# A change to a kernel

A Trainium2 kernel in raw Bass for eight cores. Each change is traced through the code before it is run; then its result is given, and at the end why.

## The inputs

The reference program's inputs, by name, type and shape, before any split over the cores:

~~~text
x: float32 [32, 128, 160]
ctx_2048: float32 [32, 128, 256]
L0_xattn_a1_wq: float32 [160, 1280]
L0_xattn_a1_wk: float32 [160, 1280]
L0_xattn_a1_wv: float32 [160, 1280]
L0_xattn_a1_wo: float32 [1280, 160]
L0_xattn_a1_bo: float32 [160]
L0_xattn_a2_wq: float32 [160, 1280]
L0_xattn_a2_wk: float32 [256, 1280]
L0_xattn_a2_wv: float32 [256, 1280]
L0_xattn_a2_wo: float32 [1280, 160]
L0_xattn_a2_bo: float32 [160]
L0_xattn_ff_w1: float32 [160, 1280]
L0_xattn_ff_b1: float32 [1280]
L0_xattn_ff_w2: float32 [640, 160]
L0_xattn_ff_b2: float32 [160]
L0_xattn_ln1_g: float32 [160]
L0_xattn_ln1_b: float32 [160]
L0_xattn_ln2_g: float32 [160]
L0_xattn_ln2_b: float32 [160]
L0_xattn_ln3_g: float32 [160]
L0_xattn_ln3_b: float32 [160]
L1_xattn_Wq: float32 [160, 160]
L1_xattn_Wk: float32 [160, 256]
L1_xattn_Wv: float32 [160, 256]
L1_xattn_Wk_ip: float32 [160, 256]
L1_xattn_Wv_ip: float32 [160, 256]
L1_xattn_Wo: float32 [160, 160]
L1_xattn_bo: float32 [160]
~~~

## The kernel

This version passes the check below. Parts that the changes do not touch are left out, as marked.

~~~python
from contextlib import ExitStack
import concourse.bass as bass
from concourse import mybir
F32 = mybir.dt.float32
F32R = mybir.dt.float32r
ACT = mybir.ActivationFunctionType
ALU = mybir.AluOpType
AX = mybir.AxisListType
CORES = 8
P = 128
B, N, C = 32 // CORES, 128, 160
T = B * N
CR = C - P
CTX = 256
KC = CTX // P
# ... lines 16 to 18 left out
FF = 4 * C
FT = FF // P
EPS = 1e-5
SCALE = float(DH) ** -0.5
VCH = 512
VCHUNKS = -(-INNER // VCH)
# ... lines 25 to 28 left out
QH = 32 // D1
Q1 = H1 // QH
W1 = B * Q1
SEGS = [(0, TEXT), (TEXT, N)]
GROUP_W = 2
OGROUPS = -(-Q1 // GROUP_W)
LAG_T, LAG_O = 3, 4
STEPS = PAIRS + LAG_O
UNITS = 2 * PAIRS
CTX_AT = 3
K_AHEAD = 2
V_LATE = {(0, 1): (0, 0), (0, 2): (0, 1), (0, 4): (1, 0), (0, 5): (1, 1), (0, 7): (2, 0), (0, 8): (2, 1), (1, 8): (2, 0), (1, 9): (2, 1)}
# ... lines 41 to 51 stand in the diff
def weight_chunks():
    order = [("k1", 0, 256), ("q1", 0, 256), ("v1", 0, 512), ("k1", 256, HALF), ("q1", 256, HALF), ("v1", 512, 1024),
             ("k1", HALF, INNER), ("q1", HALF, INNER), ("v1", 1024, INNER)]
    for name in ("k2", "v2", "q2", "w1"):
        order += [(name, 0, HALF), (name, HALF, INNER)]
# ... lines 57 to 62 left out
EARLY = 12
# ... lines 64 to 68 left out
CHUNKS_A_STEP = 2
# ... lines 70 to 72 left out
HT = T // 2
KEYS_AT = {(0, FT - 2): (2,), (0, FT - 1): (3,), (1, 0): (4,)}
# ... lines 75 to 92 left out
A_AT, B_AT = places(bank_tiles("q", "gate")), places(bank_tiles("k", "value"))
def v_slot(a, c):
    return (a + c) % 2
def build(nc, x_d, ctx_d, weights_d, rests_d, wo1, wo2, w2, b1_cols, rows, l1_kv, l1_wq, l1_wo, ident_d, mask_d, spread_d, out_d):
    es = ExitStack()
    with es:
        def sb(name, shape, dt=F32):
            return es.enter_context(nc.sbuf_tensor(name, shape, dt))
        def sem(name):
            return es.enter_context(nc.semaphore(name))
# ... lines 103 to 118 left out
        ident = sb("ident", [P, P])
        mask = sb("mask", [P, QH + 2 + Q1 * 32])
        spread = sb("spread", [P, OGROUPS, P])
# ... lines 122 to 124 left out
        head_mask, seg_mask, sum_cols = mask[:, 0:QH], mask[:, QH:QH + 2], mask[:, QH + 2:QH + 2 + Q1 * 32]
# ... lines 126 to 133 left out
        V = sb("V", [P, 2, B, VCH])
        prob = sb("prob", [P, 2, 2, T])
        pT = sb("pT", [P, 2, T])
        oT = sb("oT", [P, T])
# ... lines 138 to 140 left out
        nmx = sb("nmx", [P, 2, 2, B])
        den = sb("den", [P, 2, 2, B])
# ... lines 143 to 147 left out
        v_flat = V[:, :, :, :].rearrange("p a b n -> p (a b n)")
        hT = v_flat[:, 0:FT * T].rearrange("p (t n) -> p t n", t=FT)
        c_hi, c_lo = c_all[:, 0, :, :], c_all[:, 1, :, :]
        v_end = 2 * B * VCH
        gl = pT
        wo = [strA[:, :].rearrange("p (t n) -> p t n", n=C), strB[:, :].rearrange("p (t n) -> p t n", n=C)]
        kv_w0 = strA[:, FT * C:FT * C + 4 * C]
        kv_w = [t.rearrange("p (s n) -> p s n", s=2) for t in (kv_w0, kv_w1[:, :])]
        UNIT = Q1 * P
        kv_raw = [t[:, :, :].rearrange("p k n -> p (k n)")[:, UNIT:UNIT + 2 * C] for t in (qT, kT)]
        kv_raw += [v_flat[:, v_end - (i + 1) * 2 * C:v_end - i * 2 * C] for i in range(2)]
        assert max(B * VCH + UNIT, FT * T) <= v_end - 2 * 2 * C and UNIT + 2 * C <= 2 * T
        q_stack = [t.rearrange("p (g s d) -> p g s d", g=Q1, s=4) for t in
                   (strB[:, 2 * C:2 * C + UNIT], strB[:, 2 * C + UNIT:2 * C + 2 * UNIT], v_flat[:, B * VCH:B * VCH + UNIT],
                    staging[:, 2 * T:2 * T + UNIT])]
        k_stack = [t[:, :, :].rearrange("p k n -> p (k n)")[:, 0:UNIT].rearrange("p (g s d) -> p g s d", g=Q1, s=4)
                   for t in (qT, kT)]
        c_text, c_ip = (staging[:, i * KC * T:(i + 1) * KC * T].rearrange("p (k b n) -> p k b n", k=KC, b=B) for i in range(2))
        kT1 = staging[:, 2 * KC * T:2 * KC * T + W1 * N]
        wo3_at = 2 * KC * T + W1 * N
        wo3 = staging[:, wo3_at:wo3_at + OGROUPS * C].rearrange("p (k n) -> p k n", n=C)
        vx = [vz[:, i * H1 * 32:(i + 1) * H1 * 32] for i in range(2)]
        kbd = [split[name][i][:, k * T:(k + 1) * T] for name in ("k1", "v1") for i in range(2) for k in range(2)]
        qT1 = c_all[:, :, :, :].rearrange("p s k n -> p (s k) n")
        prob1 = prob[:, :, :, :].rearrange("p a h (q n) -> p (a h) q n", q=QH)
        wq_main = strB[:, 0:C]
        assert 2 * T + UNIT <= 2 * KC * T
# ... lines 175 to 196 stand in the diff
            sem(n) for n in ("ident_in", "ln1_in", "ln1_full", "rows_in", "const_in", "ctx_in", "wA_in", "wB_in", "kv1_in", "stored"))
        x_in = [sem(f"x_in{i}") for i in range(2)]
        stage_in = [sem(f"stage_in{i}") for i in range(SLOTS)]
        hi_done = [sem(f"hi_done{i}") for i in range(SLOTS)]
        lo_done = [sem(f"lo_done{i}") for i in range(SLOTS)]
        pool_const = sem("pool_const")
        stats_done, mv_ready, var_eps, rstd_ready, centred, scaled, ext_ready, nT_full, nhi_done, nlo_done, n_ready = (
            sem(n) for n in ("stats_done", "mv_ready", "var_eps", "rstd_ready", "centred", "scaled", "ext_ready", "nT_full",
                             "nhi_done", "nlo_done", "n_ready"))
        cT_full, chi_done, c_ready, cm_ready = (
            sem(n) for n in ("cT_full", "chi_done", "c_ready", "cm_ready"))
        a_full, b_full, a_done, b_done = (sem(n) for n in ("a_full", "b_full", "a_done", "b_done"))
        s_full, m_done, e_done, r_done, norm_done, t_full, t_done, o_full, o_done = (
            sem(n) for n in ("s_full", "m_done", "e_done", "r_done", "norm_done", "t_full", "t_done", "o_full", "o_done"))
        y_full, x_done, xb_ready = sem("y_full"), sem("x_done"), sem("xb_ready")
        xT_full, xT_done, khi_done, k_split, kT_full, kT1_done, kbd_done, v1_done = (
            sem(n) for n in ("xT_full", "xT_done", "khi_done", "k_split", "kT_full", "kT1_done", "kbd_done", "v1_done"))
        q_full, qhi_done, q_split, qT_full, qT1_done = (
            sem(n) for n in ("q_full", "qhi_done", "q_split", "qT_full", "qT1_done"))
# ... lines 216 to 221 stand in the diff
            name, part, c0, c1 = CHUNKS[i]
            k = i % SLOTS
            return staging[0:3 * CR if part == "rest" else P, k * HALF:k * HALF + c1 - c0]
        def hi_part(i):
            name, part, c0, c1 = CHUNKS[i]
# ... lines 227 to 237 left out
        def _(sp_eng):
# ... lines 239 to 258 left out
            sp_eng.dma_start(row[:, :, :], rows[2:10].unsqueeze(0).broadcast_to([P, 8, C])).then_inc(rows_in, 16)
            for i in range(LAYER_1, len(CHUNKS)):
                load(i)
                if i == CONST_AT:
                    sp_eng.dma_start(mask[:, :], mask_d).then_inc(const_in, 16)
                    sp_eng.dma_start(spread[:, :, :], spread_d).then_inc(const_in, 16)
# ... lines 265 to 269 left out
            sp_eng.dma_start(wo[0][:, 0:FT, :], w2.rearrange("(t p) n -> p t n", p=P)).then_inc(wA_in, 16)
# ... lines 271 to 273 left out
            sp_eng.dma_start(wo3, l1_wo.rearrange("k p n -> p k n")).then_inc(wo3_in, 16)
# ... lines 275 to 277 left out
            for b in range(B):
                sp_eng.wait_ge(x3_done, b + 1)
# ... lines 280 to 282 left out
        def _(pool):
# ... lines 284 to 297 left out
            def root(k):
                n, b0, b1 = PARTS[k]
                pool.wait_ge(mv_ready, B * n + b1)
                pool.tensor_tensor(rstd[:, 0, b0:b1], mv[:, b0:b1, 1], eps_t[:, b0:b1], ALU.add).then_inc(var_eps, 1)
                pool.wait_ge(var_eps, k + 1)
                pool.tensor_tensor(rstd[:, 1, b0:b1], rstd[:, 0, b0:b1], minus_half[:, b0:b1], ALU.pow).then_inc(rstd_ready, 1)
            def residual(f):
# ... lines 305 to 310 left out
                pool.tensor_tensor(xb[:, :, :], xc[:, :, :],
                                   row[:, 4 + f, :].unsqueeze(1).broadcast_to([P, B, C]), ALU.add).then_inc(xb_ready, 1)
            def normalise(u):
                for hh in range(2):
                    pool.wait_ge(r_done, 2 * u + hh + 1)
                    v = prob[:, u % 2, hh, :].rearrange("p (b n) -> p b n", b=B)
                    pool.tensor_tensor(v, v, rden[:, u % 2, hh, :].unsqueeze(2).broadcast_to([P, B, N]),
                                       ALU.mult).then_inc(norm_done, 1)
# ... lines 319 to 350 left out
            def key_halves(b):
                if b % 2 == 0:
                    pool.wait_ge(a_done, A_AT["kv", b] + 1)
                else:
                    pool.wait_ge(b_done, B_AT["kv", b] + 1)
                if b >= K_STACKS:
                    pool.wait_ge(kT_full, (Q1 * (b - K_STACKS + 1) - 1) // QGROUP + 1)
                k = kv_raw[b][:, 0:C].rearrange("p (g d) -> p g d", g=Q1).unsqueeze(2).broadcast_to([P, Q1, 2, 32])
                stack = k_stack[b % K_STACKS]
                pool.tensor_tensor(stack[:, :, 0:4:2, :].bitcast(F32R), k,
                                   zero.unsqueeze(2).unsqueeze(3).broadcast_to([P, Q1, 2, 32]), ALU.add).then_inc(khi_done, 1)
                pool.wait_ge(khi_done, b + 1)
                pool.tensor_tensor(stack[:, :, 1:4:2, :], k, stack[:, :, 0:4:2, :], ALU.subtract).then_inc(k_split, 1)
            def value_parts(b):
                pool.wait_ge(vx_zero, 1)
                if b >= 2:
                    pool.wait_ge(av1_full, Q1 * (b - 1))
                for first in range(GROUP_W):
                    count = len(range(first, Q1, GROUP_W))
                    v = kv_raw[b][:, C:2 * C].rearrange("p (g h d) -> p g h d", h=QH, d=D1)[:, first::GROUP_W]
                    for sg in range(2):
                        to = vx[b % 2].rearrange("p (g h r) -> p g h r", h=QH, r=32)[:, first::GROUP_W]
                        r0 = (2 * first + sg) * D1
                        last = pool.tensor_tensor(to[:, :, :, r0:r0 + D1], v,
                                                  seg_mask[:, sg:sg + 1].unsqueeze(2).unsqueeze(3).broadcast_to([P, count, QH, D1]),
                                                  ALU.mult)
                last.then_inc(v1_done, 1)
            def block_keys(w):
                pool.wait_ge(kT1_done, w // QGROUP + 1)
                if w >= KBD_SLOTS:
                    pool.wait_ge(s1_full, w - KBD_SLOTS + 1)
                pool.tensor_tensor(kbd[w % KBD_SLOTS].rearrange("p (h n) -> p h n", h=QH),
                                   kT1[:, w * N:(w + 1) * N].unsqueeze(1).broadcast_to([P, QH, N]),
                                   head_mask.unsqueeze(2).broadcast_to([P, QH, N]), ALU.mult).then_inc(kbd_done, 1)
# ... lines 385 to 390 left out
                key_halves(b)
            pool.wait_ge(const_in, 16 * 3)
            for w in range(KBD_SLOTS):
                block_keys(w)
                if w == 1:
# ... lines 396 to 405 stand in the diff
                act.wait_ge(stage_in[i % SLOTS], 16 * (i // SLOTS + 1))
                nc.scalar.activation(hi_part(i), slot(i), ACT.Copy).then_inc(hi_done[i % SLOTS], 1)
            def norm_halves(k):
                n, b0, b1 = PARTS[k]
                t = slice(b0 * N, b1 * N)
                act.wait_ge(nT_full, 2 * k + 1)
                nc.scalar.activation(n_hi[:, t], norm_banks[k][0][:, t], ACT.Copy).then_inc(nhi_done, 1)
                act.wait_ge(nT_full, 2 * k + 2)
                nc.scalar.activation(n_rest[0:3 * CR, t], norm_banks[k][1][0:3 * CR, t], ACT.Copy).then_inc(nhi_done, 1)
            def v_copy_a(a, c, j):
                n = min(VCH, INNER - c * VCH)
                act.wait_ge(a_full, A_AT["v", a, c, j] + 1)
                nc.scalar.activation(V[:, v_slot(a, c), 2 * j, 0:n], pA[:, 0:n], ACT.Copy).then_inc(a_done, 1)
            def q_copy(a, p):
                act.wait_ge(a_full, A_AT["q", a, p] + 1)
                if a * PAIRS + p >= 2:
                    act.wait_ge(s_full, 2 * (a * PAIRS + p - 1))
                nc.scalar.activation(qT[:, p % 2, :], pA[:, :], ACT.Copy, scale=SCALE).then_inc(a_done, 1)
            def t_copies(a, p):
                u = a * PAIRS + p
                for hh in range(2):
# ... lines 427 to 431 left out
                    nc.scalar.activation(pT[:, hh, :], pT_[:, :], ACT.Copy).then_inc(t_done, 1)
            def exps(a, p):
                u = a * PAIRS + p
                for hh in range(2):
# ... lines 436 to 438 left out
                    for b in range(B):
                        last = nc.scalar.activation(prob[:, u % 2, hh, b * N:(b + 1) * N], pS[hh][:, b * N:(b + 1) * N],
# ... lines 441 to 443 left out
            def kv_copy(b):
                if b % 2 == 0:
                    act.wait_ge(a_full, A_AT["kv", b] + 1)
                else:
                    act.wait_ge(b_full, B_AT["kv", b] + 1)
                bank = (pA, pB)[b % 2]
                nc.scalar.activation(kv_raw[b][:, 0:C], bank[:, 0:C], ACT.Copy, scale=SCALE1)
                nc.scalar.activation(kv_raw[b][:, C:2 * C], bank[:, C:2 * C],
                                     ACT.Copy).then_inc((a_done, b_done)[b % 2], 1)
            nc.scalar.dma_start(ident[:, :], ident_d).then_inc(ident_in, 16)
            nc.scalar.dma_start(ln1[:, :], rows[0:2].rearrange("r c -> (r c)").unsqueeze(0)).then_inc(ln1_in, 16)
# ... lines 455 to 463 left out
            for a in range(2):
                if a == 1:
                    for c, j in ((0, 0), (0, 1), (1, 0), (1, 1)):
# ... lines 467 to 469 left out
                        act.wait_ge(b_full, B_AT["v", 1, c, j] + 1)
                        nc.scalar.activation(V[:, v_slot(1, c), 2 * j + 1, :], pB[:, :], ACT.Copy).then_inc(b_done, 1)
                for s in range(STEPS):
# ... lines 473 to 477 left out
                    if a == 0 and s == CTX_AT:
                        for kc in range(KC):
                            act.wait_ge(cT_full, kc + 1)
                            nc.scalar.activation(c_hi[:, kc, :], pY[kc][:, :], ACT.Copy).then_inc(chi_done, 1)
# ... lines 482 to 487 left out
            def key_copy(j):
                act.wait_ge(kT_full, j + 1)
                nc.scalar.activation(kT1[:, j * T:(j + 1) * T], pS[j % 2][:, :], ACT.Copy).then_inc(kT1_done, 1)
            nc.scalar.activation(warm[:, 1:2], warm[:, 0:1], ACT.Gelu)
            def gate(h, t):
                k = h * FT + t
                act.wait_ge(a_full, A_AT["gate", h, t] + 1)
                if k == 0:
                    act.wait_ge(const_in, 16 * 3)
                if k >= 2:
                    act.wait_ge(b_done, B_AT["value", (k - 2) // FT, (k - 2) % FT] + 1)
                nc.scalar.activation(gl[:, k % 2, 0:HT], pA[:, 0:HT], ACT.Gelu, bias=b1c[:, FT + t:FT + t + 1]).then_inc(a_done, 1)
                for j in KEYS_AT.get((h, t), ()):
                    key_copy(j)
            def input_copies(i):
                act.wait_ge(xT_full, i + 1)
                t = slice(i * HT, (i + 1) * HT)
                nc.scalar.activation(xT[:, t], x_banks[i][:, 0:HT], ACT.Copy)
                nc.scalar.activation(xTr[:, t], x_banks[i][0:CR, HT:T], ACT.Copy).then_inc(xT_done, 1)
# ... lines 507 to 516 stand in the diff
                kv_copy(b)
            norm_halves(2)
            key_copy(0)
            for t in range(FT):
                gate(0, t)
# ... lines 522 to 524 left out
            for t in range(FT):
                gate(1, t)
                if t == 0:
                    input_copies(0)
                if t == 1:
                    for b in range(2):
                        query_high(b)
# ... lines 532 to 561 stand in the diff
                return nc.tensor.matmul(out, l, r, start=start, stop=stop, skip_group_check=True)
            waited = set()
            def weights_ready(name, cols):
                for i, (n, _, c0, c1) in enumerate(CHUNKS):
                    if n == name and c0 < cols.stop and cols.start < c1 and i not in waited:
                        waited.add(i)
                        pe.wait_ge(lo_done[i % SLOTS], i // SLOTS + 1)
            def terms(name, cols, toks, by_token):
                if name in ("k2", "v2"):
                    hi, lo = split[name]
                    pairs = [(w[:, kc, cols], c[:, kc, toks]) for kc in range(KC)
                             for w, c in ((hi, c_hi), (hi, c_lo), (lo, c_hi))]
                else:
                    hi, lo, rest = split[name]
                    pairs = [(hi[:, cols], n_hi[:, toks]), (lo[:, cols], n_hi[:, toks]), (hi[:, cols], n_lo[:, toks]),
                             (rest[:, cols], n_rest[0:3 * CR, toks])]
                return [(t, w) if by_token else (w, t) for w, t in pairs]
            def product(out, passes, norm):
                for i, (l, r) in enumerate(passes):
# ... lines 581 to 587 left out
                    last = mm(out, l, r, i == 0, i == len(passes) - 1)
                return last
            def into_a(i, name, cols, toks=slice(0, T), by_token=False, n=T, norm=None):
                weights_ready(name, cols)
                if i > 0:
                    pe.wait_ge(a_done, i)
                product(pA[:, 0:n], terms(name, cols, toks, by_token), norm).then_inc(a_full, 1)
            def into_b(i, name, cols, toks=slice(0, T), by_token=False, n=T, norm=None):
                weights_ready(name, cols)
                if i > 0:
                    pe.wait_ge(b_done, i)
                product(pB[:, 0:n], terms(name, cols, toks, by_token), norm).then_inc(b_full, 1)
# ... lines 600 to 627 left out
            def scores(a, p):
                u = a * PAIRS + p
                pe.wait_ge(a_done, A_AT["q", a, p] + 1)
                pe.wait_ge(b_done, B_AT["k", a, p] + 1)
# ... lines 632 to 640 left out
            def weigh(a, p):
# ... lines 642 to 645 left out
                pe.wait_ge(a_done, A_AT["v", a, p // 4, 1] + 1)
                pe.wait_ge(b_done, B_AT["v", a, p // 4, 1] + 1)
# ... lines 648 to 666 left out
            def keys_values(b, kc):
# ... lines 668 to 671 left out
                bank, done, full, at = (pA, a_done, a_full, A_AT) if b % 2 == 0 else (pB, b_done, b_full, B_AT)
                if kc == 0:
                    pe.wait_ge(done, at["kv", b])
# ... lines 675 to 678 left out
            def key_transposes(j):
# ... lines 680 to 683 left out
                pe.wait_ge(k_split, (QGROUP * j + QGROUP - 1) // Q1 + 1)
# ... lines 685 to 690 left out
            for i in range(WARM_UP):
                nc.tensor.transpose(pS0[:, 0:P], ident[:, :], ident[:, :])
                if i == ROW_AT:
                    pe.wait_ge(pool_const, 4)
                    pe.wait_ge(ln1_in, 16)
                    mm(pS1[:, 0:2 * C], ones[:, :], ln1[:, :], True, True).then_inc(ln1_full, 1)
# ... lines 697 to 741 left out
            def feed_forward(h, t):
                toks = slice(h * HT, (h + 1) * HT)
                if t < FT:
                    into_a(A_AT["gate", h, t], "w1", slice(FF + t * P, FF + (t + 1) * P), toks, n=HT,
                           norm=2 + h if t == 0 else None)
                    into_b(B_AT["value", h, t], "w1", slice(t * P, (t + 1) * P), toks, n=HT)
                for j in KEYS_AT.get((h, t), ()):
                    key_transposes(j)
                if t >= 1:
                    pe.wait_ge(b_done, B_AT["value", h, t - 1] + 1)
                    pe.wait_ge(n_ready, len(PARTS))
                    for b in range(2 * h, 2 * h + 2):
                        last = mm(yout(b), hT[:, t - 1, b * N:(b + 1) * N], wo[0][:, t - 1, :],
                                  t == 1 and b % 2 == 0, t == FT)
                    if t == FT:
# ... lines 757 to 764 stand in the diff
                    last = nc.tensor.transpose(x_banks[i][0:CR, (2 + k) * N:(3 + k) * N], xc[:, 2 * i + k, P:C], ident[:, :])
                last.then_inc(xT_full, 1)
            def queries(b):
                if b % 2 == 0:
                    pe.wait_ge(xT_done, b // 2 + 1)
                if b == 0:
                    pe.wait_ge(kT1_done, GROUPS)
                    pe.wait_ge(wB_in, 16 * 3)
                t = slice(b * N, (b + 1) * N)
# ... lines 774 to 783 stand in the diff
                    last = nc.tensor.transpose(qT_at[j][:, k * N:(k + 1) * N], q_stack[b][:, g, :, :].rearrange("p s d -> p (s d)"),
# ... lines 785 to 798 stand in the diff
            norm_transposes(2)
            key_transposes(0)
            for t in range(FT + 1):
                feed_forward(0, t)
# ... lines 803 to 805 left out
            for t in range(FT):
                feed_forward(1, t)
# ... lines 808 to 812 left out
                if t == 2:
                    query_transposes(0)
                if t == 3:
                    for w in range(2):
# ... lines 817 to 883 stand in the diff
                dve.wait_ge(hi_done[i % SLOTS], i // SLOTS + 1)
                lo, raw, hi = lo_operands(i)
                nc.vector.tensor_tensor(lo, raw, hi, ALU.subtract).then_inc(lo_done[i % SLOTS], 1)
            def high(i):
                dve.wait_ge(stage_in[i % SLOTS], 16 * (i // SLOTS + 1))
                if CHUNKS[i][0] == "w1" and CHUNKS[i - 1][0] != "w1":
                    dve.wait_ge(a_full, A_AT["q", 0, PAIRS - 1] + 1)
# ... lines 891 to 900 left out
            def norm_row(i):
                return pS1[:, i * C:(i + 1) * C] if i < 2 else row[:, i - 2, :]
            def norm_centre(k):
                n, b0, b1 = PARTS[k]
                for b in range(b0, b1):
                    dve.wait_ge(mv_ready, B * n + b + 1)
                    nc.vector.scalar_tensor_tensor(out=n_ext[:, b, 0:C], in0=xc[:, b, :], scalar=mv[:, b, 0:1],
                                                   in1=norm_row(2 * n), op0=ALU.subtract, op1=ALU.mult).then_inc(centred, 1)
            def norm_scale(k):
                n, b0, b1 = PARTS[k]
                dve.wait_ge(rstd_ready, k + 1)
                for b in range(b0, b1):
                    dve.wait_ge(centred, B * n + b + 1)
                    nc.vector.scalar_tensor_tensor(out=n_ext[:, b, 0:C], in0=n_ext[:, b, 0:C], scalar=rstd[:, 1, b:b + 1],
                                                   in1=norm_row(2 * n + 1), op0=ALU.mult, op1=ALU.add).then_inc(scaled, 1)
                    if b % 2 == 1:
                        dve.wait_ge(scaled, B * n + b + 1)
                        nc.vector.tensor_copy(n_ext[:, b - 1:b + 1, C:C + 2 * CR].rearrange("p b (s c) -> p b s c", s=2),
                                              n_ext[:, b - 1:b + 1, P:C].unsqueeze(2).broadcast_to([P, 2, 2, CR])).then_inc(
# ... lines 920 to 929 left out
            def v_copy_b(a, c, j):
                n = min(VCH, INNER - c * VCH)
                dve.wait_ge(b_full, B_AT["v", a, c, j] + 1)
                nc.vector.tensor_copy(V[:, v_slot(a, c), 2 * j + 1, 0:n], pB[:, 0:n]).then_inc(b_done, 1)
            def v_copies(a, c, j):
                n = min(VCH, INNER - c * VCH)
                dve.wait_ge(a_full, A_AT["v", a, c, j] + 1)
                nc.vector.tensor_copy(V[:, v_slot(a, c), 2 * j, 0:n], pA[:, 0:n]).then_inc(a_done, 1)
                v_copy_b(a, c, j)
            def k_copy(a, p):
                dve.wait_ge(b_full, B_AT["k", a, p] + 1)
                if a * PAIRS + p >= 2:
                    dve.wait_ge(s_full, 2 * (a * PAIRS + p - 1))
                nc.vector.tensor_copy(kT[:, p % 2, :], pB[:, :]).then_inc(b_done, 1)
# ... lines 944 to 949 left out
            def reciprocals(a, p):
                u = a * PAIRS + p
                for hh in range(2):
# ... lines 953 to 955 left out
                    nc.vector.reciprocal(rden[:, u % 2, hh, :], den[:, u % 2, hh, :]).then_inc(r_done, 1)
            def t_copy(a, p, hh):
# ... lines 958 to 961 left out
                nc.vector.tensor_copy(pT[:, hh, :], pT_[:, :]).then_inc(t_done, 1)
            def o_copy(a, p):
                dve.wait_ge(o_full, a * PAIRS + p + 1)
                nc.vector.tensor_copy(oT[:, :], pO[:, :]).then_inc(o_done, 1)
# ... lines 966 to 983 left out
            def split_chunks(s):
                first = EARLY + (s - 1) * CHUNKS_A_STEP
# ... lines 986 to 1029 left out
            def hidden(h, t):
                k = h * FT + t
                dve.wait_ge(b_full, B_AT["value", h, t] + 1)
                dve.wait_ge(a_done, A_AT["gate", h, t] + 1)
                nc.vector.scalar_tensor_tensor(out=hT[:, t, h * HT:(h + 1) * HT], in0=pB[:, 0:HT], scalar=b1c[:, t:t + 1],
                                               in1=gl[:, k % 2, 0:HT], op0=ALU.add, op1=ALU.mult).then_inc(b_done, 1)
            def query_lows(b):
                dve.wait_ge(qhi_done, 2 * (b // 2) + 2 if b >= 2 else b + 1)
# ... lines 1038 to 1074 stand in the diff
                nc.vector.tensor_tensor(xc[:, b, :], y1, xb[:, b, :], ALU.add).then_inc(x3_done, 1)
            dve.wait_ge(const_in, 16 * 3)
            for t in range(FT):
                hidden(0, t)
                if t == 0:
                    norm_lows(3)
            add_residual(2, [0])
            for t in range(FT):
                hidden(1, t)
# ... lines 1084 to 1107 stand in the diff
    from concourse.bass_utils import run_bass_kernel_spmd as run
    def f(name):
        return np.asarray(inputs[name])
    a = {"x": f("x"), "ctx": f("ctx_2048"), "wo1": f("L0_xattn_a1_wo"), "wo2": f("L0_xattn_a2_wo"), "w2": f("L0_xattn_ff_w2"),
         "b1_cols": f("L0_xattn_ff_b1").reshape(2 * FT, P).T}
# ... lines 1113 to 1121 left out
    kv = [np.concatenate([f(f"L1_xattn_Wk{s}").T, f(f"L1_xattn_Wv{s}").T], axis=1).reshape(KC, P, 2 * C) for s in ("", "_ip")]
    a["l1_kv"] = np.concatenate(kv, axis=2)
    a["l1_wq"] = f("L1_xattn_Wq").T
    heads_wo = f("L1_xattn_Wo").T.reshape(Q1, QH, D1, C)
    wo3 = np.zeros((OGROUPS, QH, GROUP_W, 2, D1, C), np.float32)
    for g in range(Q1):
        wo3[g // GROUP_W, :, g % GROUP_W] = heads_wo[g][:, None]
    a["l1_wo"] = wo3.reshape(OGROUPS, P, C)
    heads = np.arange(P)[:, None] % 32 // D1 == np.arange(QH)[None, :]
    text = np.arange(P)[:, None] < TEXT
    sums = np.zeros((P, Q1, 32), bool)
    sums[:, 0, 2 * Q1:] = True
    spread = np.zeros((QH, 32, OGROUPS, QH, GROUP_W, 2, D1), np.float32)
    for g in range(Q1):
        for sg in range(2):
            sums[:, g, 2 * g + sg] = (text if sg == 0 else ~text)[:, 0]
            for h in range(QH):
                spread[h, 2 * g + sg, g // GROUP_W, h, g % GROUP_W, sg] = 1.0
    a["mask"] = np.concatenate([heads, text, ~text, sums.reshape(P, Q1 * 32)], axis=1).astype(np.float32)
    a["spread"] = spread.reshape(P, OGROUPS, P)
# ... lines 1142 to 1155 left out
~~~

## The check

Each version is built for the chip and then run in the instruction-level simulator with its race detector on. The run must end, and the outputs must be finite and agree with the reference within bounds. A version can fail by a data race, a semaphore race, a deadlock, NaN or inf, wrong values, a read of memory that it has not written, or a refusal by the build. The simulator fills memory that was never written with NaN and refuses most reads of bytes that still belong to an earlier tile.

## Change 1, to the kernel above

~~~diff
--- before.py
+++ after.py
@@ -41,11 +41,12 @@
 FILL_AT = STEPS - 2
 KV_AT = {PAIRS + 2: 0, PAIRS + 3: 1}
 WARM_UP, ROW_AT = 24, 2
-LAG1_T, LAG1_V = 2, 4
+ROUNDS = W1 // 2
+LAG1_T, LAG1_V = 2, 3
+SPLIT_ROUNDS = tuple(r for r in range(ROUNDS) if (2 * r + 1) % Q1 == 0)
 QGROUP = VCH // P
 GROUPS = W1 // QGROUP
 KBD_SLOTS = 8
-QUERY_AT = {4: 2, 6: 3}
 K_STACKS = 2
 HALF = INNER // 2
 SLOTS = 8
@@ -175,22 +176,28 @@
         xT = staging[:, 0:T]
         xTr = staging[0:CR, T:2 * T]
         oT1 = v_flat[:, 0:2 * OGROUPS * N].rearrange("p (b k n) -> p b k n", b=2, k=OGROUPS)
-        rden1 = v_flat[:, 2 * OGROUPS * N:2 * OGROUPS * N + N]
-        o_raw = v_flat[:, 2 * OGROUPS * N + N:2 * OGROUPS * N + N + OGROUPS * N]
-        pA, pB, pS0, pS1, pT_, pO, pY0, pY1 = (es.enter_context(nc.psum_tensor(n, [P, 512], F32)) for n in
-                                               ("pA", "pB", "pS0", "pS1", "pT_", "pO", "pY0", "pY1"))
+        o_at, r_at = 2 * OGROUPS * N, 2 * OGROUPS * N + (OGROUPS + 1) * N
+        o_raw, sums_raw = v_flat[:, o_at:o_at + OGROUPS * N], v_flat[:, o_at + OGROUPS * N:r_at]
+        rden1, r1_raw = v_flat[:, r_at:r_at + N], v_flat[:, r_at + N:r_at + N + OGROUPS * N]
+        odd_at = B * VCH + UNIT
+        pT_pairs = [[pT[:, 0, :], pT[:, 1, :]], [oT[:, :], v_flat[:, odd_at:odd_at + T]]]
+        assert r_at + N + OGROUPS * N <= B * VCH and odd_at + T <= v_end - 2 * 2 * C
+        pAB, pS01 = (es.enter_context(nc.psum_tensor(n, [P, 1024], F32)) for n in ("pAB", "pS01"))
+        pA, pB, pS0, pS1 = (pair[:, i * 512:(i + 1) * 512] for pair in (pAB, pS01) for i in range(2))
+        pT_, pO, pY0, pY1 = (es.enter_context(nc.psum_tensor(n, [P, 512], F32)) for n in ("pT_", "pO", "pY0", "pY1"))
+        pairs = [pS01, pAB]
         pS = [pS0, pS1]
         pY = [pY0, pY1]
         norm_banks = [(pT_, pO)] * 3 + [(pY0, pY1)]
-        x_banks = [pT_, pA]
+        x_banks = [pT_, pY1]
         q_at = [pS0[:, 0:C], pS1[:, 0:C], pY1[:, 0:C], pY1[:, C:2 * C]]
         pT1 = [pT_, pY0]
-        qT_at = [pY0 if j < 2 else pB for j in range(GROUPS)]
-        y1 = pA[:, 0:C]
-        o1 = [bank[:, 0:OGROUPS * N] for bank in (pO, pY1)]
-        sums1 = [bank[:, OGROUPS * N:OGROUPS * N + N] for bank in (pO, pY1)]
-        r1 = pA[:, 0:OGROUPS * N]
+        qT_at = [pY0 if j < 2 else pY1 for j in range(GROUPS)]
+        y1 = pY1[:, 0:C]
+        o1, sums1 = pO[:, 0:OGROUPS * N], pO[:, OGROUPS * N:OGROUPS * N + N]
+        r1 = pY1[:, 0:OGROUPS * N]
         r1_last = [bank[:, 0:N] for bank in (pB, pT_, pY0)]
+        tops = [t[:, :, :, :].rearrange("p a h b -> p (a h b)").rearrange("p (s h) -> p s h", s=2) for t in (nmx, den)]
         def yout(b):
             return pY[b // 2][:, (b % 2) * C:(b % 2) * C + C]
         ident_in, ln1_in, ln1_full, rows_in, const_in, ctx_in, wA_in, wB_in, kv1_in, stored = (
@@ -216,6 +223,7 @@
         s1_full, mx1_done, sub1_done, e1_done, t1_full, t1_done, av1_full, r1_done, r1_full, o_copied, o1_done, vx_zero = (
             sem(n) for n in ("s1_full", "mx1_done", "sub1_done", "e1_done", "t1_full", "t1_done", "av1_full", "r1_done",
                              "r1_full", "o_copied", "o1_done", "vx_zero"))
+        r1_copied, last_done = sem("r1_copied"), sem("last_done")
         y1_full, x3_done, wo3_in = sem("y1_full"), sem("x3_done"), sem("wo3_in")
         block = es.enter_context(nc.Block())
         def slot(i):
@@ -396,10 +404,19 @@
                     value_parts(0)
             value_parts(1)
             residual(3)
+            def attended(b):
+                pool.wait_ge(r1_copied, b + 1)
+                if b >= 2:
+                    pool.wait_ge(y1_full, b - 1)
+                pool.tensor_tensor(oT1[:, b % 2, :, :].rearrange("p k n -> p (k n)"), o_raw, r1_raw, ALU.mult).then_inc(o1_done, 1)
             for w in range(KBD_SLOTS, W1):
                 block_keys(w)
-                if w in (Q1 + LAG1_V + KBD_SLOTS - 1, W1 - 1):
-                    value_parts(2 if w < W1 - 1 else 3)
+                if w == W1 - 5:
+                    value_parts(2)
+            attended(0)
+            value_parts(3)
+            for b in range(1, B - 1):
+                attended(b)
         @block.scalar
         def _(act):
             def high(i):
@@ -507,10 +524,10 @@
             def query_copy(j):
                 act.wait_ge(qT_full, j + 1)
                 if j >= 4:
-                    act.wait_ge(s1_full, QGROUP * (j - 3))
+                    act.wait_ge(s1_full, QGROUP)
                 nc.scalar.activation(qT1[:, j % 4, :], qT_at[j][:, :], ACT.Copy).then_inc(qT1_done, 1)
             def query_high(b):
-                act.wait_ge(q_full, b + 1)
+                act.wait_ge(q_full, b + 1 if b < 2 else B)
                 q = q_at[b].rearrange("p (g d) -> p g d", g=Q1).unsqueeze(2).broadcast_to([P, Q1, 2, 32])
                 nc.scalar.activation(q_stack[b][:, :, 0:2, :].bitcast(F32R), q, ACT.Copy).then_inc(qhi_done, 1)
             for b in range(len(KV_AT), B):
@@ -532,30 +549,47 @@
                 if t == 2:
                     query_copy(0)
             nc.scalar.activation(warm[:, 1:2], warm[:, 0:1], ACT.Exp)
-            for s in range(W1 + LAG1_V + 2):
-                w = s - LAG1_T
-                if 0 <= w < W1:
+            def turned_copies(r):
+                for i in range(2):
+                    w = 2 * r + i
                     act.wait_ge(t1_full, w + 1)
-                    if w >= 2:
-                        act.wait_ge(av1_full, w - 1)
-                    nc.scalar.activation(pT[:, w % 2, :], pT1[w % 2][:, :], ACT.Copy).then_inc(t1_done, 1)
-                w = s
-                if w < W1:
-                    act.wait_ge(sub1_done, w + 1)
-                    nc.scalar.activation(prob1[:, w % 4, :, :], prob1[:, w % 4, :, :], ACT.Exp).then_inc(e1_done, 1)
-                if s == 1:
+                    if r >= 2:
+                        act.wait_ge(av1_full, w - 3)
+                    nc.scalar.activation(pT_pairs[r % 2][i], pT1[i][:, :], ACT.Copy).then_inc(t1_done, 1)
+            def window_exps(r):
+                act.wait_ge(sub1_done, r + 1)
+                both = prob1[:, 2 * (r % 2):2 * (r % 2) + 2, :, :]
+                nc.scalar.activation(both, both, ACT.Exp).then_inc(e1_done, 1)
+            def attended_copy(b):
+                act.wait_ge(av1_full, Q1 * (b + 1))
+                if b >= 1:
+                    act.wait_ge(o1_done, b)
+                if b < B - 1:
+                    nc.scalar.activation(v_flat[:, o_at:r_at], pO[:, :], ACT.Copy).then_inc(o_copied, 1)
+                else:
+                    act.wait_ge(r1_done, B)
+                    nc.scalar.activation(o_raw, o1, ACT.Copy).then_inc(o_copied, 1)
+            def spread_copy(b):
+                act.wait_ge(r1_full, b + 1)
+                nc.scalar.activation(r1_raw, r1, ACT.Copy).then_inc(r1_copied, 1)
+            query_copy(1)
+            for r in range(ROUNDS + LAG1_V):
+                if r == 1:
                     input_copies(1)
-                if s == 3:
+                if r in (5, 8, 10):
+                    attended_copy((5, 8, 10).index(r))
+                if 0 <= r - LAG1_T < ROUNDS:
+                    turned_copies(r - LAG1_T)
+                if r == 2:
                     for b in range(2, B):
                         query_high(b)
-                if s < W1 and s % QGROUP == 1 and s // QGROUP + 1 < GROUPS:
-                    query_copy(s // QGROUP + 1)
-                b, at = divmod(s - (Q1 - 1) - LAG1_V - 1, Q1)
-                if at == 0 and 0 <= b < B:
-                    act.wait_ge(r1_done, b + 1)
-                    if b >= 1:
-                        act.wait_ge(o1_done, b)
-                    nc.scalar.activation(o_raw, o1[b % 2], ACT.Copy).then_inc(o_copied, 1)
+                if r in (6, 9, 11):
+                    spread_copy((6, 9, 11).index(r))
+                if r < ROUNDS:
+                    window_exps(r)
+                if 3 <= r < 6:
+                    query_copy(r - 1)
+            attended_copy(B - 1)
         @block.tensor
         def _(pe):
             def mm(out, l, r, start, stop):
@@ -757,8 +791,6 @@
                         last.then_inc(y_full, 1)
             def input_transposes(i):
                 pe.wait_ge(x_done, 3 + i)
-                if i == 1:
-                    pe.wait_ge(a_done, len(A_AT))
                 for k in range(2):
                     nc.tensor.transpose(x_banks[i][:, k * N:(k + 1) * N], xc[:, 2 * i + k, 0:P], ident[:, :])
                 for k in range(2):
@@ -774,10 +806,8 @@
                 mm(q_at[b], xT[:, t], wq_main, b < 3, False)
                 mm(q_at[b], xTr[:, t], rest1[:, :], False, b != 2).then_inc(q_full, 1)
             def query_transposes(j):
-                pe.wait_ge(q_split, (QGROUP * j + QGROUP - 1) // Q1 + 1)
-                if j == 2:
-                    pe.wait_ge(b_done, len(B_AT))
-                elif j > 0:
+                pe.wait_ge(q_split, (QGROUP * j + QGROUP - 1) // Q1 + 1 if j < 2 else B)
+                if j > 0:
                     pe.wait_ge(qT1_done, j)
                 for k in range(QGROUP):
                     b, g = divmod(QGROUP * j + k, Q1)
@@ -785,14 +815,67 @@
                                                ident[:, :])
                 last.then_inc(qT_full, 1)
             def window_scores(w):
+                r = w // 2
                 pe.wait_ge(kbd_done, w + 1)
                 pe.wait_ge(qT1_done, w // QGROUP + 1)
-                if w < 2:
+                if r == 0:
                     pe.wait_ge(q_split, w + 1)
+                elif r == 1:
+                    pe.wait_ge(a_done, len(A_AT))
+                    pe.wait_ge(b_done, len(B_AT))
                 else:
-                    pe.wait_ge(sub1_done, w - 1)
-                mm(pS[w % 2][:, :], qT1[:, w // QGROUP % 4, w % QGROUP * N:(w % QGROUP + 1) * N], kbd[w % KBD_SLOTS],
-                   True, True).then_inc(s1_full, 1)
+                    pe.wait_ge(sub1_done, r - 1)
+                mm(pairs[r % 2][:, w % 2 * 512:w % 2 * 512 + 512], qT1[:, w // QGROUP % 4, w % QGROUP * N:(w % QGROUP + 1) * N],
+                   kbd[w % KBD_SLOTS], True, True).then_inc(s1_full, 1)
+            def window_transposes(r):
+                pe.wait_ge(e1_done, r + 1)
+                for i in range(2):
+                    w = 2 * r + i
+                    if w == 1:
+                        pe.wait_ge(qT1_done, 2)
+                    if r >= 1:
+                        pe.wait_ge(t1_done, w - 1)
+                    for h in range(QH):
+                        last = nc.tensor.transpose(pT1[i][:, h * N:(h + 1) * N], prob1[:, w % 4, h, :], ident[:, :])
+                    last.then_inc(t1_full, 1)
+            def window_values(w):
+                b, g = divmod(w, Q1)
+                k, first = divmod(g, GROUP_W)
+                pe.wait_ge(t1_done, w + 1)
+                pe.wait_ge(v1_done, b + 1)
+                if g == 0 and b >= 1:
+                    pe.wait_ge(o_copied, b)
+                for h in range(QH):
+                    z = (g * QH + h) * 32
+                    mm(o1[32 * h:32 * h + 32, k * N:(k + 1) * N], vx[b % 2][:, z:z + 32],
+                       pT_pairs[w // 2 % 2][w % 2][:, h * N:(h + 1) * N], g == 0, first == GROUP_W - 1)
+                for h in range(QH):
+                    last = mm(sums1[32 * h:32 * h + 32, :], sum_cols[:, g * 32:g * 32 + 32],
+                              pT_pairs[w // 2 % 2][w % 2][:, h * N:(h + 1) * N], False, g == Q1 - 1)
+                last.then_inc(av1_full, 1)
+            def spread_sums(b):
+                pe.wait_ge(r1_done, b + 1)
+                if b >= 1:
+                    pe.wait_ge(x3_done, b)
+                else:
+                    pe.wait_ge(qT1_done, GROUPS)
+                for k in range(OGROUPS):
+                    if b == B - 1:
+                        mm(r1_last[k], spread[:, k, :], rden1, True, True).then_inc(r1_full, 1)
+                    else:
+                        last = mm(r1[:, k * N:(k + 1) * N], spread[:, k, :], rden1, True, True)
+                if b < B - 1:
+                    last.then_inc(r1_full, 1)
+            def y1_product(b):
+                if b == 0:
+                    pe.wait_ge(wo3_in, 16)
+                if b < B - 1:
+                    pe.wait_ge(o1_done, b + 1)
+                for k in range(OGROUPS):
+                    if b == B - 1:
+                        pe.wait_ge(last_done, k + 1)
+                    last = mm(y1, oT1[:, b % 2, k, :], wo3[:, k, :], k == 0, k == OGROUPS - 1)
+                last.then_inc(y1_full, 1)
             for b in range(len(KV_AT), B):
                 for kc in range(KC):
                     keys_values(b, kc)
@@ -817,67 +900,32 @@
                         window_scores(w)
                 if t == 4:
                     query_transposes(1)
-            for s in range(W1 + LAG1_V + 3):
-                if 2 <= s < W1:
-                    window_scores(s)
-                if 1 < s < W1 and s % QGROUP == 1 and s // QGROUP + 1 < GROUPS:
-                    query_transposes(s // QGROUP + 1)
-                if s == 0:
-                    feed_forward(1, FT)
-                if s == 2:
+            feed_forward(1, FT)
+            for r in range(1, ROUNDS + LAG1_V):
+                if r == 2:
                     input_transposes(1)
-                if s == 3:
+                if r < ROUNDS:
+                    for i in range(2):
+                        window_scores(2 * r + i)
+                if r - LAG1_V in SPLIT_ROUNDS:
+                    window_values(2 * (r - LAG1_V))
+                if 0 <= r - LAG1_T < ROUNDS:
+                    window_transposes(r - LAG1_T)
+                if r == 2:
                     for b in range(2, B):
                         queries(b)
-                w = s - LAG1_T
-                if 0 <= w < W1:
-                    pe.wait_ge(e1_done, w + 1)
-                    if w == 1:
-                        pe.wait_ge(qT1_done, 2)
-                    if w >= 2:
-                        pe.wait_ge(t1_done, w - 1)
-                    for h in range(QH):
-                        last = nc.tensor.transpose(pT1[w % 2][:, h * N:(h + 1) * N], prob1[:, w % 4, h, :], ident[:, :])
-                    last.then_inc(t1_full, 1)
-                w = s - LAG1_V
-                if 0 <= w < W1:
-                    b, g = divmod(w, Q1)
-                    k, first = divmod(g, GROUP_W)
-                    pe.wait_ge(t1_done, w + 1)
-                    pe.wait_ge(v1_done, b + 1)
-                    if g == 0:
-                        if b >= 2:
-                            pe.wait_ge(o1_done, b - 1)
-                        if b == 1:
-                            pe.wait_ge(q_split, B)
-                    for h in range(QH):
-                        z = (g * QH + h) * 32
-                        mm(o1[b % 2][32 * h:32 * h + 32, k * N:(k + 1) * N], vx[b % 2][:, z:z + 32],
-                           pT[:, w % 2, h * N:(h + 1) * N], g == 0, first == GROUP_W - 1)
-                    for h in range(QH):
-                        last = mm(sums1[b % 2][32 * h:32 * h + 32, :], sum_cols[:, g * 32:g * 32 + 32],
-                                  pT[:, w % 2, h * N:(h + 1) * N], False, g == Q1 - 1)
-                    last.then_inc(av1_full, 1)
-                b, at = divmod(s - (Q1 - 1) - LAG1_V - 1, Q1)
-                if at == 0 and 0 <= b < B:
-                    pe.wait_ge(r1_done, b + 1)
-                    if b >= 1:
-                        pe.wait_ge(x3_done, b)
-                    for k in range(OGROUPS):
-                        if b == B - 1:
-                            mm(r1_last[k], spread[:, k, :], rden1, True, True).then_inc(r1_full, 1)
-                        else:
-                            last = mm(r1[:, k * N:(k + 1) * N], spread[:, k, :], rden1, True, True)
-                    if b < B - 1:
-                        last.then_inc(r1_full, 1)
-                b, at = divmod(s - (Q1 - 1) - LAG1_V - 3, Q1)
-                if at == 0 and 0 <= b < B:
-                    if b == 0:
-                        pe.wait_ge(wo3_in, 16)
-                    for k in range(OGROUPS):
-                        pe.wait_ge(o1_done, b + 1 + (k if b == B - 1 else 0))
-                        last = mm(y1, oT1[:, b % 2, k, :], wo3[:, k, :], k == 0, k == OGROUPS - 1)
-                    last.then_inc(y1_full, 1)
+                if 3 <= r < 6:
+                    query_transposes(r - 1)
+                if r in (6, 9, 11):
+                    spread_sums((6, 9, 11).index(r))
+                if r in (7, 10):
+                    y1_product((7, 10).index(r))
+                if 0 <= r - LAG1_V < ROUNDS:
+                    for i in range(r - LAG1_V in SPLIT_ROUNDS, 2):
+                        window_values(2 * (r - LAG1_V) + i)
+            y1_product(B - 2)
+            spread_sums(B - 1)
+            y1_product(B - 1)
         @block.vector
         def _(dve):
             def low(i):
@@ -1038,37 +1086,34 @@
                 q = q_at[b].rearrange("p (g d) -> p g d", g=Q1).unsqueeze(2).broadcast_to([P, Q1, 2, 32])
                 stack = q_stack[b]
                 nc.vector.tensor_tensor(stack[:, :, 2:4, :], q, stack[:, :, 0:2, :], ALU.subtract).then_inc(q_split, 1)
-            def shift(w):
-                sc = pS[w % 2][:, :].rearrange("p (h n) -> p h n", h=QH)
-                top = nmx[:, w % 2, :, :]
-                dve.wait_ge(s1_full, w + 1)
+            def shift(r):
+                sc = pairs[r % 2][:, :].rearrange("p (h n) -> p h n", n=N)
+                to = prob1[:, 2 * (r % 2):2 * (r % 2) + 2, :, :].rearrange("p w h n -> p (w h) n")
+                top = tops[r % 2]
+                dve.wait_ge(s1_full, 2 * r + 2)
                 for sg, (s0, s1) in enumerate(SEGS):
                     nc.vector.tensor_reduce(top[:, sg, :], sc[:, :, s0:s1], AX.X, ALU.max, negate=True).then_inc(mx1_done, 1)
-                if w >= 4:
-                    dve.wait_ge(t1_full, w - 3)
+                if r >= 2:
+                    dve.wait_ge(t1_full, 2 * r - 2)
                 for sg, (s0, s1) in enumerate(SEGS):
-                    dve.wait_ge(mx1_done, 2 * w + sg + 1)
-                    last = nc.vector.tensor_tensor(prob1[:, w % 4, :, s0:s1], sc[:, :, s0:s1],
-                                                   top[:, sg, :].unsqueeze(2).broadcast_to([P, QH, s1 - s0]), ALU.add)
+                    dve.wait_ge(mx1_done, 2 * r + sg + 1)
+                    last = nc.vector.tensor_tensor(to[:, :, s0:s1], sc[:, :, s0:s1],
+                                                   top[:, sg, :].unsqueeze(2).broadcast_to([P, 2 * QH, s1 - s0]), ALU.add)
                 last.then_inc(sub1_done, 1)
             def sums_inverted(b):
-                dve.wait_ge(av1_full, Q1 * (b + 1))
+                if b < B - 1:
+                    dve.wait_ge(o_copied, b + 1)
+                else:
+                    dve.wait_ge(av1_full, W1)
                 if b >= 1:
                     dve.wait_ge(r1_full, b)
-                nc.vector.reciprocal(rden1, sums1[b % 2]).then_inc(r1_done, 1)
-            def attended(b):
-                dve.wait_ge(o_copied, b + 1)
-                if b >= 2:
-                    dve.wait_ge(y1_full, b - 1)
-                if b < B - 1:
-                    dve.wait_ge(r1_full, b + 1)
-                    nc.vector.tensor_tensor(oT1[:, b % 2, :, :].rearrange("p k n -> p (k n)"), o_raw, r1,
-                                            ALU.mult).then_inc(o1_done, 1)
-                else:
-                    for k in range(OGROUPS):
-                        dve.wait_ge(r1_full, b + 1 + k)
-                        nc.vector.tensor_tensor(oT1[:, b % 2, k, :], o_raw[:, k * N:(k + 1) * N], r1_last[k],
-                                                ALU.mult).then_inc(o1_done, 1)
+                nc.vector.reciprocal(rden1, sums_raw if b < B - 1 else sums1).then_inc(r1_done, 1)
+            def attended_last():
+                dve.wait_ge(o_copied, B)
+                for k in range(OGROUPS):
+                    dve.wait_ge(r1_full, B + k)
+                    nc.vector.tensor_tensor(oT1[:, (B - 1) % 2, k, :], o_raw[:, k * N:(k + 1) * N], r1_last[k],
+                                            ALU.mult).then_inc(last_done, 1)
             def result(b):
                 dve.wait_ge(xb_ready, 4)
                 dve.wait_ge(y1_full, b + 1)
@@ -1084,24 +1129,22 @@
                 if t == 1:
                     for b in range(2):
                         query_lows(b)
-                if t == 3:
-                    shift(0)
-            shift(1)
+            shift(0)
             add_residual(2, [1])
-            for s in range(W1 + LAG1_V + 4):
-                if 2 <= s < W1:
-                    shift(s)
-                if s in QUERY_AT:
-                    query_lows(QUERY_AT[s])
-                b, at = divmod(s - (Q1 - 1) - LAG1_V, Q1)
-                if at == 0 and 0 <= b < B:
-                    sums_inverted(b)
-                b, at = divmod(s - (Q1 - 1) - LAG1_V - 2, Q1)
-                if at == 0 and 0 <= b < B:
-                    attended(b)
-                b, at = divmod(s - (Q1 - 1) - LAG1_V - 4, Q1)
-                if at == 0 and 0 <= b < B:
-                    result(b)
+            for r in range(1, ROUNDS + LAG1_V):
+                if r < ROUNDS:
+                    shift(r)
+                if r == 2:
+                    for b in range(2, B):
+                        query_lows(b)
+                if r in (5, 8, 10):
+                    sums_inverted((5, 8, 10).index(r))
+                if r in (7, 10):
+                    result((7, 10).index(r))
+            result(B - 2)
+            sums_inverted(B - 1)
+            attended_last()
+            result(B - 1)
 def kernel(**inputs):
     import numpy as np
     import concourse.bacc as bacc
~~~

### Trace

1. Hunks in order.
- Constants: `ROUNDS`, `LAG1_V = 3`, `SPLIT_ROUNDS`; `QUERY_AT` goes.
- Layout: `sums_raw`, `r1_raw`, `pT_pairs`; two-bank `pAB`, `pS01`; several users move from pA/pB to pY1; one `o1`/`sums1` in pO; `tops` over nmx and den.
- Semaphores `r1_copied`, `last_done`.
- Pool: `attended`, new place for `value_parts`.
- ACT: round loop, `attended_copy`, `spread_copy`.
- PE: waits in input/query transposes, round loop.
- DVE: `shift(r)` on pairs, `attended_last`, round loop.

2. Numbers. `(g d)` over C=160 with d=32 gives Q1=5; B=4, W1=20, QH=4, OGROUPS=3, FT=5, GROUPS=5, ROUNDS=10. `SPLIT_ROUNDS` holds r with (2r+1)%5==0, so (2, 7).

3. Layout of v_flat (4096 columns): oT1 0:768, o_raw 768:1152, sums_raw 1152:1280, rden1 1280:1408, r1_raw 1408:1792, within 2048. The odd slot is 2688:3200, above q_stack[2] (2048:2688) and hT (0:2560), below kv_raw (3456 up). Both asserts hold. The ACT copy to `v_flat[:, o_at:r_at]` is 512 wide, matching pO.

4. PSUM: two tensors of 4 KiB and four of 2 KiB make 16 KiB, the same 8 banks. Each score matmul writes one 512-column half, so one bank. `shift` reads both banks in one DVE instruction; the Trainium skill's advanced-details page says trn2 can read several PSUM banks in one instruction. `top[:, sg, :]` is [P, 8] against 8 rows of sc. DVE takes one PSUM operand there and in `attended_last`; Pool's `attended` has only SBUF operands, which its lack of PSUM access requires.

5. Does round 1 overwrite pA/pB too soon? `window_scores(2)` waits `a_done >= len(A_AT)` and `b_done >= len(B_AT)`, so the last gate and hidden reads are over. Round 0 uses pS0/pS1 behind `q_split >= w + 1`. From r=2, `sub1_done >= r - 1` means the pair of round r-2 was read.

6. pY1 now carries much, so its users are followed in order. FF(1,FT) writes yout(2,3); `add_residual(2, [1])` reads. `input_transposes(1)` waits `x_done >= 4` (the residual's own lines are left out). ACT `input_copies(1)` raises xT_done to 2; `queries(2)` waits for that. Query 2 starts with flag True, clearing the bank's bits, and query 3 with False overwrites clear columns. ACT reads only after `q_full >= B`, so query 3 cannot collide with reading query 2; DVE waits `qhi_done` 4. `query_transposes(2)` waits `q_split >= B`; those for 3 and 4 wait `qT1_done >= j`. `spread_sums(0)` waits `qT1_done >= GROUPS`; `y1_product(0)` waits `o1_done`, which follows `r1_copied`; `spread_sums(1)` waits `x3_done >= 1`. Every handover is ordered.

7. pO is now single-buffered. Window 5 (b=1, g=0) waits `o_copied >= 1`. The copy waits `av1_full >= 5`, window 4. Is that a cycle inside one round? At r=5, r-3=2 is split: `window_values(4)` is issued before the transposes, and window 5 at the end through `range(True, 2)`. At r=10 windows 14 and 15 do likewise. Window 10 at r=8 needs av1_full 10, reached at r=7. No cycle. For b=3 DVE reads sums1 first and ACT waits `r1_done >= B`, so the two readers do not meet in the bank.

8. Has_written bits in pO: g=0 with flag True on each quadrant h clears that bank quadrant; the k=1, k=2 and sums columns then overwrite once, and the k=1 and sums columns accumulate after that. The order of g inside a batch is unchanged by the split.

9. Slots of turned windows. `turned_copies(r)` at r>=2 waits `av1_full >= w - 3`: w=4 needs 1, window 0, the last reader of that slot; w=19 needs 16, window 15. At r=0 it overwrites pT, which is gl; ACT already waited `sub1_done >= 1`, after the last hidden on DVE's in-order queue. oT and the odd slot were layer 0 operands of earlier PE work, and `t1_full` comes from later PE instructions, which complete in order.

10. prob1: `shift(r)` waits `t1_full >= 2r - 2`; r=2 needs 2 (round 0 transposed), r=9 needs 16 (round 7). pT1 banks: `t1_done >= w - 1` covers w-2. pY0 also held query group 1; `qT1_done >= 2` at w=1 covers that.

11. Deadlock, early trips. ACT r=1 blocks in `input_copies(1)` on PE r=2, whose first step needs only x_done 4 from DVE before its loop; PE r=1 needs no ACT work of r>=1. PE r=2 then needs sub1_done 1, e1_done 1 and xT_done 2, all reachable. DVE r=2 gets t1_full 2 before `query_lows(2)`; ACT `query_high` precedes `window_exps(2)` and needs only PE's queries. PE r=3 gets q_split 4.

12. Middle trips. Query copies 2, 3, 4 are at ACT r=3, 4, 5; scores need group 2 at r=4, group 3 at r=6, group 4 at r=8. Pool: `value_parts(2)` after w=15 waits av1_full 5 (PE r=5); kbd 16 is needed only at r=8. `block_keys(19)` needs s1_full 12 (r=5). Then `attended(0)` needs r1_copied 1 (ACT r=6), and PE r=7 waits o1_done 1. `value_parts(3)` needs av1_full 10, at the end of PE r=7 after that product; window 15 at r=10 needs v1_done 4. `attended(1)` needs ACT r=9, before PE r=10's product. The chain advances.

13. Last trips. PE r=12 does windows 18 and 19. `y1_product(2)` needs o1_done 3; DVE `result(2)` gives x3_done 3, `sums_inverted(3)` gives r1_done 4. `spread_sums(3)` writes pB, pT_, pY0: pB was read by `shift(9)` before r1_done 4; the others are covered by t1_done 20. `r1_full` goes 4, 5, 6, matching `B + k`; `last_done` matches k+1.

14. Reused SBUF. o_raw: `attended_copy(b)` waits `o1_done >= b`, which also follows the read of sums_raw. r1_raw: `spread_copy(1)` follows `attended_copy(1)` and its o1_done 1. rden1: `r1_full >= b`. oT1 slot 0: Pool waits `y1_full >= 1`; slot 1: `result(2)` waited y1_full 3. Each semaphore here has one incrementing engine.

15. The riskiest new access is the overwriting of single-buffered pO by the next batch; `pe.wait_ge(o_copied, b)` with the split rounds closes it. pY1's many uses close too. No fault was found, so a pass is forecast; residual doubt lies in left-out residual and helper lines.

Verdict before the run: it passes the check (chance of passing: 85 in 100).

### Result

The version passed the check. It also gave the right result on a Trainium2 chip.

## Why change 1 passed

A near version failed with a data race:

~~~text
PsumBankConflict: PSUM bank conflict (core 0): Activation READ(pY1) and the earlier PE WRITE(pY1) both use PSUM bank 7, partitions 0-31, and nothing orders them: the earlier instruction is PE instruction #1090 and engine Activation is only synchronized with PE instructions through #1089.
Prior Instruction I-2634 :  PE Matmult out=[dt.float32@pY1_set+160:[[512, 128], [1, 160]]] in=[dt.float32@strB_set:[[1600, 128], [1, 160]], dt.float32@staging_set+384:[[5120, 128], [1, 128]]] start_tensor_calc=False stop_tensor_calc=False tile_size=(128, 128) tile_position=(0, 0) 
[cut]
~~~

From that version to this one:

~~~diff
--- before.py
+++ after.py
@@ -528,5 +528,5 @@
                 nc.scalar.activation(qT1[:, j % 4, :], qT_at[j][:, :], ACT.Copy).then_inc(qT1_done, 1)
             def query_high(b):
-                act.wait_ge(q_full, b + 1)
+                act.wait_ge(q_full, b + 1 if b < 2 else B)
                 q = q_at[b].rearrange("p (g d) -> p g d", g=Q1).unsqueeze(2).broadcast_to([P, Q1, 2, 32])
                 nc.scalar.activation(q_stack[b][:, :, 0:2, :].bitcast(F32R), q, ACT.Copy).then_inc(qhi_done, 1)
@@ -807,5 +807,5 @@
                 mm(q_at[b], xTr[:, t], rest1[:, :], False, b != 2).then_inc(q_full, 1)
             def query_transposes(j):
-                pe.wait_ge(q_split, (QGROUP * j + QGROUP - 1) // Q1 + 1)
+                pe.wait_ge(q_split, (QGROUP * j + QGROUP - 1) // Q1 + 1 if j < 2 else B)
                 if j > 0:
                     pe.wait_ge(qT1_done, j)
~~~

The tightest place is bank pY1 (bank 7), where queries 2 and 3 lie side by side: `q_at` puts them at `pY1[:, 0:C]` and `pY1[:, C:2 * C]`. PE writes query 3 right after query 2, and ACT and DVE have to read query 2 out of the same bank. `act.wait_ge(q_full, b + 1 if b < 2 else B)` keeps ACT away until all four queries are complete.

The near version had `b + 1`, so for b=2 ACT waited only for `q_full >= 3`. Its message shows the consequence: an Activation read of pY1 unordered with a PE matmul at `pY1_set+160`, the start of query 3, with stationary operand at `staging_set+384`, tokens of b=3. The columns are disjoint, but the Trainium skill's PSUM page says two engines collide per bank and quadrant, not per address; the message names the same kind of conflict.

The second differing line, `... + 1 if j < 2 else B`, makes `query_transposes(2)` wait for `q_split >= 4`, not 3. That group writes all of pY1 through `qT_at`, so with 3 DVE could likely still be reading query 3 there. The message does not name this pair.

The handover of pO rests on `pe.wait_ge(o_copied, b)`, while `qT1_done`, `o1_done` and `x3_done` order pY1's later users.

The trace in hindsight. Step 6 decided it: ACT reads "only after `q_full >= B`", and the transposes wait `q_split >= B`; these are exactly the near version's missing waits.

Two details were recounted. Step 11 says "PE r=2 then needs sub1_done 1, e1_done 1": in its order that round also calls `window_transposes(0)`, which needs e1_done 1, and window_scores(4) needs `sub1_done >= 1`, so those values hold; no error there. Step 13's counts (r1_full 4, 5, 6) recount correctly. 

Steps 6 and 9 rested partly on left-out lines, for the residual's reads and the layer 0 operands. The pass settles the doubt about residual and helper lines for the simulator, and the chip run gave the right result.

To carry over. When two results share one PSUM bank, check that a reader on another engine waits for the last matmul into that bank, and that the next writer waits for the last reader, even where the columns are disjoint.
